# Two alternating sets of bf16 part buffers for the split of the edge attributes before the stack table is built

A Trainium2 kernel in raw Bass, reviewed for correctness before it was run.

## The reference

~~~python
import numpy as np
import jax
import jax.numpy as jnp
def _softmax(x, axis=-1):
    return jax.nn.softmax(x, axis=axis)
def _gelu(x):
    return jax.nn.gelu(x, approximate=True)
def _silu(x):
    return jax.nn.silu(x)
def _sigmoid(x):
    return jax.nn.sigmoid(x)
def _layernorm(x, axis=-1, eps=1e-05):
    m = jnp.mean(x, axis=axis, keepdims=True)
    v = jnp.var(x, axis=axis, keepdims=True)
    return (x - m) / jnp.sqrt(v + eps)
def _scatter_add(tgt, idx, src, axis=0):
    return tgt.at[idx].add(src)
def _segment_sum(src, seg, n):
    return jax.ops.segment_sum(src, seg, n)
kernel_name = 'mk_gnn_resnorm_d4_gnn_r32_164522'
def setup_inputs(seed: int=0):
    np.random.seed(seed)
    _w = jnp.asarray
    def _rec_inputs():
        import jax
        import jax.numpy as jnp
        _gk = jax.random.key(seed)
        x = -0.000125 + 0.9999 * jax.random.normal(jax.random.fold_in(_gk, 1), (4096, 256), jnp.float32)
        src = jax.random.randint(jax.random.fold_in(_gk, 2), (65536,), 0, 4096, jnp.int32)
        dst = jnp.minimum((4096 * jax.random.uniform(jax.random.fold_in(_gk, 3), (65536,)) ** 2.0).astype(jnp.int32), 131071)
        _o = jnp.argsort(dst, stable=True)
        src = src[_o]
        dst = dst[_o]
        edge_attr_16 = 0.000241658 + 0.999772 * jax.random.normal(jax.random.fold_in(_gk, 12), (65536, 16), jnp.float32)
        edge_weight = jax.random.uniform(jax.random.fold_in(_gk, 14), (65536,), jnp.float32, 0.0, 1)
        return (x, src, dst, edge_attr_16, edge_weight)
    x, src, dst, edge_attr_16, edge_weight = _rec_inputs()
    def _L0_gnn_setup():
        import jax, jax.numpy as jnp
        import numpy as np
        N = 4096
        E = 16384
        G = 128
        D = 256
        L = 5
        FE = 16
        EPS = 1e-05
        key = jax.random.key(seed)
        ks = jax.random.split(key, 24)
        s = 0.05
        x = jax.random.normal(ks[0], (N, D), jnp.float32)
        edge_index = jax.random.randint(ks[1], (2, E), 0, N, jnp.int32)
        edge_attr = jax.random.normal(ks[2], (E, FE), jnp.float32)
        batch = jnp.repeat(jnp.arange(G, dtype=jnp.int32), N // G)
        We = jax.random.normal(ks[3], (L, FE, D), jnp.float32) * s
        be = jnp.zeros((L, D), jnp.float32)
        W1 = jax.random.normal(ks[4], (L, D, 2 * D), jnp.float32) * s
        b1 = jnp.zeros((L, 2 * D), jnp.float32)
        W2 = jax.random.normal(ks[5], (L, 2 * D, D), jnp.float32) * s
        b2 = jnp.zeros((L, D), jnp.float32)
        bn_g = jnp.ones((L, D), jnp.float32)
        bn_b = jnp.zeros((L, D), jnp.float32)
        bn_m = jax.random.normal(ks[6], (L, D), jnp.float32) * 0.1
        bn_v = jax.random.uniform(ks[7], (L, D), jnp.float32, 0.5, 1.5)
        Wv1 = jax.random.normal(ks[8], (L - 1, D, D), jnp.float32) * s
        bv1 = jnp.zeros((L - 1, D), jnp.float32)
        vn_g = jnp.ones((L - 1, D), jnp.float32)
        vn_b = jnp.zeros((L - 1, D), jnp.float32)
        vn_m = jax.random.normal(ks[9], (L - 1, D), jnp.float32) * 0.1
        vn_v = jax.random.uniform(ks[10], (L - 1, D), jnp.float32, 0.5, 1.5)
        Wv2 = jax.random.normal(ks[11], (L - 1, D, D), jnp.float32) * s
        bv2 = jnp.zeros((L - 1, D), jnp.float32)
        vn_emb0 = jnp.zeros((D,), jnp.float32)
        return dict(x=x, edge_index=edge_index, edge_attr=edge_attr, batch=batch, vn_emb0=vn_emb0, We=We, be=be, W1=W1, b1=b1, W2=W2, b2=b2, bn_g=bn_g, bn_b=bn_b, bn_m=bn_m, bn_v=bn_v, Wv1=Wv1, bv1=bv1, vn_g=vn_g, vn_b=vn_b, vn_m=vn_m, vn_v=vn_v, Wv2=Wv2, bv2=bv2)
    _L0_gnn_all = _L0_gnn_setup()
    _L0_gnn_in = {k: v for k, v in _L0_gnn_all.items() if k in ('vn_emb0', 'We', 'be', 'W1', 'b1', 'W2', 'b2', 'bn_g', 'bn_b', 'bn_m', 'bn_v', 'Wv1', 'bv1', 'vn_g', 'vn_b', 'vn_m', 'vn_v', 'Wv2', 'bv2')}
    del _L0_gnn_all
    def _L1_gnn_setup():
        import jax, jax.numpy as jnp
        import numpy as np
        N, E, C = (50000, 25000, 256)
        EPS = 1e-05
        key = jax.random.key(seed)
        ks = jax.random.split(key, 6)
        s = 1.0 / np.sqrt(C)
        return {'x': jax.random.normal(ks[0], (N, C), jnp.float32), 'edge_weight': jax.random.uniform(ks[1], (E,), jnp.float32), 'W_rel': jax.random.normal(ks[2], (C, C), jnp.float32) * s, 'b_rel': jnp.zeros((C,), jnp.float32), 'W_root': jax.random.normal(ks[3], (C, C), jnp.float32) * s, 'gamma': jnp.ones((C,), jnp.float32), 'beta': jnp.zeros((C,), jnp.float32), 'edge_index': jax.random.randint(ks[4], (2, E), 0, N, jnp.int32), 'batch': jnp.zeros((N,), jnp.int32)}
    _L1_gnn_all = _L1_gnn_setup()
    _L1_gnn_in = {k: v for k, v in _L1_gnn_all.items() if k in ('W_rel', 'b_rel', 'W_root', 'gamma', 'beta')}
    del _L1_gnn_all
    def _L2_gnn_setup():
        import jax, jax.numpy as jnp
        import numpy as np
        N = 50000
        E = 25000
        IN = 256
        H = 8
        C = 32
        NEG_SLOPE = 0.2
        key = jax.random.key(seed)
        k0, k1, k2, k3, k4 = jax.random.split(key, 5)
        x = jax.random.normal(k0, (N, IN), jnp.float32)
        edge_index = jax.random.randint(k1, (2, E), 0, N, dtype=jnp.int64)
        W = jax.random.normal(k2, (IN, H * C), jnp.float32) / np.sqrt(IN).astype(np.float32)
        att_src = jax.random.normal(k3, (H, C), jnp.float32) * 0.1
        att_dst = jax.random.normal(k4, (H, C), jnp.float32) * 0.1
        bias = jnp.zeros((H * C,), jnp.float32)
        return {'x': x, 'edge_index': edge_index, 'W': W, 'att_src': att_src, 'att_dst': att_dst, 'bias': bias}
    _L2_gnn_all = _L2_gnn_setup()
    _L2_gnn_in = {k: v for k, v in _L2_gnn_all.items() if k in ('W', 'att_src', 'att_dst', 'bias')}
    del _L2_gnn_all
    def _L3_gnn_setup():
        import jax, jax.numpy as jnp
        import numpy as np
        N_NODES = 50000
        def _gcn_conv(h, src, dst, norm, W, b, n_nodes):
            h = h @ W
            msg = h[src] * norm[:, None]
            out = jax.ops.segment_sum(msg, dst, num_segments=n_nodes)
            return out + b
        key = jax.random.key(seed)
        ks = jax.random.split(key, 9)
        d = 256
        E = 25000
        inp = {'x': jax.random.normal(ks[0], (N_NODES, d), dtype=jnp.float32), 'edge_index': jax.random.randint(ks[1], (2, E), 0, N_NODES, dtype=jnp.int64)}
        scale = 1.0 / np.sqrt(d)
        for i in range(3):
            inp[f'W{i + 1}'] = jax.random.normal(ks[2 + 2 * i], (d, d), dtype=jnp.float32) * scale
            inp[f'b{i + 1}'] = jnp.zeros((d,), dtype=jnp.float32)
        return inp
    _L3_gnn_all = _L3_gnn_setup()
    _L3_gnn_in = {k: v for k, v in _L3_gnn_all.items() if k in ('W1', 'b1', 'W2', 'b2', 'W3', 'b3')}
    del _L3_gnn_all
    return {'x': x, 'src': src, 'dst': dst, 'edge_attr_16': edge_attr_16, 'edge_weight': edge_weight, 'L0_gnn_vn_emb0': _L0_gnn_in['vn_emb0'], 'L0_gnn_We': _L0_gnn_in['We'], 'L0_gnn_be': _L0_gnn_in['be'], 'L0_gnn_W1': _L0_gnn_in['W1'], 'L0_gnn_b1': _L0_gnn_in['b1'], 'L0_gnn_W2': _L0_gnn_in['W2'], 'L0_gnn_b2': _L0_gnn_in['b2'], 'L0_gnn_bn_g': _L0_gnn_in['bn_g'], 'L0_gnn_bn_b': _L0_gnn_in['bn_b'], 'L0_gnn_bn_m': _L0_gnn_in['bn_m'], 'L0_gnn_bn_v': _L0_gnn_in['bn_v'], 'L0_gnn_Wv1': _L0_gnn_in['Wv1'], 'L0_gnn_bv1': _L0_gnn_in['bv1'], 'L0_gnn_vn_g': _L0_gnn_in['vn_g'], 'L0_gnn_vn_b': _L0_gnn_in['vn_b'], 'L0_gnn_vn_m': _L0_gnn_in['vn_m'], 'L0_gnn_vn_v': _L0_gnn_in['vn_v'], 'L0_gnn_Wv2': _L0_gnn_in['Wv2'], 'L0_gnn_bv2': _L0_gnn_in['bv2'], 'L1_gnn_W_rel': _L1_gnn_in['W_rel'], 'L1_gnn_b_rel': _L1_gnn_in['b_rel'], 'L1_gnn_W_root': _L1_gnn_in['W_root'], 'L1_gnn_gamma': _L1_gnn_in['gamma'], 'L1_gnn_beta': _L1_gnn_in['beta'], 'L2_gnn_W': _L2_gnn_in['W'], 'L2_gnn_att_src': _L2_gnn_in['att_src'], 'L2_gnn_att_dst': _L2_gnn_in['att_dst'], 'L2_gnn_bias': _L2_gnn_in['bias'], 'L3_gnn_W1': _L3_gnn_in['W1'], 'L3_gnn_b1': _L3_gnn_in['b1'], 'L3_gnn_W2': _L3_gnn_in['W2'], 'L3_gnn_b2': _L3_gnn_in['b2'], 'L3_gnn_W3': _L3_gnn_in['W3'], 'L3_gnn_b3': _L3_gnn_in['b3']}
def reference(x, src, dst, edge_attr_16, edge_weight, L0_gnn_vn_emb0, L0_gnn_We, L0_gnn_be, L0_gnn_W1, L0_gnn_b1, L0_gnn_W2, L0_gnn_b2, L0_gnn_bn_g, L0_gnn_bn_b, L0_gnn_bn_m, L0_gnn_bn_v, L0_gnn_Wv1, L0_gnn_bv1, L0_gnn_vn_g, L0_gnn_vn_b, L0_gnn_vn_m, L0_gnn_vn_v, L0_gnn_Wv2, L0_gnn_bv2, L1_gnn_W_rel, L1_gnn_b_rel, L1_gnn_W_root, L1_gnn_gamma, L1_gnn_beta, L2_gnn_W, L2_gnn_att_src, L2_gnn_att_dst, L2_gnn_bias, L3_gnn_W1, L3_gnn_b1, L3_gnn_W2, L3_gnn_b2, L3_gnn_W3, L3_gnn_b3):
    import jax
    import jax.numpy as jnp
    def _L0_gnn_ref(x, edge_index, edge_attr, batch, vn_emb0, We, be, W1, b1, W2, b2, bn_g, bn_b, bn_m, bn_v, Wv1, bv1, vn_g, vn_b, vn_m, vn_v, Wv2, bv2):
        import jax, jax.numpy as jnp
        import numpy as np
        N = 4096
        E = 16384
        G = 128
        D = 256
        L = 5
        FE = 16
        EPS = 1e-05
        src, dst = (edge_index[0], edge_index[1])
        vn = jnp.tile(vn_emb0[None, :], (G, 1))
        h = x
        for l in range(L):
            h_in = h + vn[batch]
            emsg = jax.nn.relu(h_in[src] + edge_attr @ We[l] + be[l])
            agg = jax.ops.segment_sum(emsg, dst, num_segments=N)
            t = h_in + agg
            t = jax.nn.relu(t @ W1[l] + b1[l]) @ W2[l] + b2[l]
            t = (t - bn_m[l]) * (bn_g[l] * jax.lax.rsqrt(bn_v[l] + EPS)) + bn_b[l]
            if l < L - 1:
                t = jax.nn.relu(t)
            h = t + h_in
            if l < L - 1:
                vt = jax.ops.segment_sum(h_in, batch, num_segments=G) + vn
                z = vt @ Wv1[l] + bv1[l]
                z = (z - vn_m[l]) * (vn_g[l] * jax.lax.rsqrt(vn_v[l] + EPS)) + vn_b[l]
                z = jax.nn.relu(z) @ Wv2[l] + bv2[l]
                vn = vn + z
        return h
    def _L1_gnn_ref(x, edge_weight, W_rel, b_rel, W_root, gamma, beta, edge_index, batch):
        import jax, jax.numpy as jnp
        import numpy as np
        N, E, C = (50000, 25000, 256)
        EPS = 1e-05
        src, dst = (edge_index[0], edge_index[1])
        msg = x[src] * edge_weight[:, None]
        agg = jax.ops.segment_sum(msg, dst, num_segments=x.shape[0])
        out = agg @ W_rel.T + b_rel + x @ W_root.T
        mean = out.mean(axis=0)
        var = out.var(axis=0)
        out = (out - mean) * jax.lax.rsqrt(var + EPS) * gamma + beta
        out = jax.nn.relu(out)
        out = jax.nn.relu(out + x)
        return out
    def _L2_gnn_ref(x, edge_index, W, att_src, att_dst, bias):
        import jax, jax.numpy as jnp
        import numpy as np
        N = 50000
        E = 25000
        IN = 256
        H = 8
        C = 32
        NEG_SLOPE = 0.2
        n = x.shape[0]
        loops = jnp.arange(n, dtype=edge_index.dtype)
        ei = jnp.concatenate([edge_index, jnp.stack([loops, loops], axis=0)], axis=1)
        src, dst = (ei[0], ei[1])
        h = (x @ W).reshape(n, H, C)
        a_src = jnp.sum(h * att_src, axis=-1)
        a_dst = jnp.sum(h * att_dst, axis=-1)
        alpha = jax.nn.leaky_relu(a_src[src] + a_dst[dst], NEG_SLOPE)
        amax = jax.ops.segment_max(alpha, dst, num_segments=n)
        amax = jnp.where(jnp.isfinite(amax), amax, 0.0)
        ex = jnp.exp(alpha - amax[dst])
        denom = jax.ops.segment_sum(ex, dst, num_segments=n)
        coef = ex / (denom[dst] + 1e-16)
        msg = h[src] * coef[:, :, None]
        out = jax.ops.segment_sum(msg, dst, num_segments=n)
        return out.reshape(n, H * C) + bias
    def _L3_gnn_ref(x, edge_index, W1, b1, W2, b2, W3, b3):
        import jax, jax.numpy as jnp
        import numpy as np
        N_NODES = 50000
        def _gcn_conv(h, src, dst, norm, W, b, n_nodes):
            h = h @ W
            msg = h[src] * norm[:, None]
            out = jax.ops.segment_sum(msg, dst, num_segments=n_nodes)
            return out + b
        n = x.shape[0]
        loop = jnp.arange(n, dtype=edge_index.dtype)
        src = jnp.concatenate([edge_index[0], loop])
        dst = jnp.concatenate([edge_index[1], loop])
        deg = jax.ops.segment_sum(jnp.ones_like(dst, dtype=x.dtype), dst, num_segments=n)
        dinv = jnp.where(deg > 0, jax.lax.rsqrt(deg), 0.0)
        norm = dinv[src] * dinv[dst]
        h = _gcn_conv(x, src, dst, norm, W1, b1, n)
        h = jax.nn.relu(h)
        h = _gcn_conv(h, src, dst, norm, W2, b2, n)
        h = jax.nn.relu(h)
        h = _gcn_conv(h, src, dst, norm, W3, b3, n)
        return h
    edge_index = jnp.stack([src, dst])
    batch0 = jnp.zeros((4096,), jnp.int32)
    x = _layernorm(x + _L0_gnn_ref(x, edge_index, edge_attr_16, batch0, L0_gnn_vn_emb0, L0_gnn_We, L0_gnn_be, L0_gnn_W1, L0_gnn_b1, L0_gnn_W2, L0_gnn_b2, L0_gnn_bn_g, L0_gnn_bn_b, L0_gnn_bn_m, L0_gnn_bn_v, L0_gnn_Wv1, L0_gnn_bv1, L0_gnn_vn_g, L0_gnn_vn_b, L0_gnn_vn_m, L0_gnn_vn_v, L0_gnn_Wv2, L0_gnn_bv2), axis=-1)
    x = _layernorm(x + _L1_gnn_ref(x, edge_weight, L1_gnn_W_rel, L1_gnn_b_rel, L1_gnn_W_root, L1_gnn_gamma, L1_gnn_beta, edge_index, batch0), axis=-1)
    x = _layernorm(x + _L2_gnn_ref(x, edge_index, L2_gnn_W, L2_gnn_att_src, L2_gnn_att_dst, L2_gnn_bias), axis=-1)
    x = _layernorm(x + _L3_gnn_ref(x, edge_index, L3_gnn_W1, L3_gnn_b1, L3_gnn_W2, L3_gnn_b2, L3_gnn_W3, L3_gnn_b3), axis=-1)
    return x
_drawn_inputs = setup_inputs
def setup_inputs(seed=0):
    import zlib
    import numpy as np
    out = dict(_drawn_inputs(seed))
    spreads = {'L0_gnn_vn_emb0': (0.0, 0.1),
     'L0_gnn_be': (0.0, 0.8),
     'L0_gnn_b1': (0.0, 0.8),
     'L0_gnn_b2': (0.0, 0.8),
     'L0_gnn_bn_g': (1.0, 0.2),
     'L0_gnn_bn_b': (0.0, 0.8),
     'L0_gnn_bv1': (0.0, 0.8),
     'L0_gnn_vn_g': (1.0, 0.2),
     'L0_gnn_vn_b': (0.0, 0.8),
     'L0_gnn_bv2': (0.0, 0.8),
     'L1_gnn_b_rel': (0.0, 0.8),
     'L1_gnn_gamma': (1.0, 0.566),
     'L1_gnn_beta': (0.0, 0.1),
     'L2_gnn_bias': (0.0, 0.1),
     'L3_gnn_b1': (0.0, 0.1),
     'L3_gnn_b2': (0.0, 0.1),
     'L3_gnn_b3': (0.0, 0.1)}
    factors = {'edge_attr_16': 8.0,
     'edge_weight': 2.668,
     'L0_gnn_We': 8.0,
     'L0_gnn_bn_m': 8.0,
     'L0_gnn_vn_m': 8.0,
     'L1_gnn_W_root': 5.554,
     'L2_gnn_att_src': 4.32,
     'L2_gnn_att_dst': 8.0}
    for name, (base, spread) in spreads.items():
        noise = np.random.default_rng([zlib.crc32(name.encode()), seed]).standard_normal(out[name].shape)
        drawn = base * np.exp(spread * noise) if base else spread * noise
        out[name] = jnp.asarray(drawn.astype(out[name].dtype))
    for name, factor in factors.items():
        out[name] = (out[name] * factor).astype(out[name].dtype)
    return out
~~~

## The kernel before

This version failed with a data race:

~~~text
RaceCondition: Single-core race (core 0)
WRITE(tab) without proper synchronization with prior op READ(tab) which is DVE instruction #43, but this WRITE is only synchronized with DVE instructions through #42.
Prior Instruction I-357 : DVE TensorCopy wait:S[split_step]>=5 out=[dt.bfloat16@tT_set:[[1024, 128], [128, 8], [1, 48]]] in=[dt.bfloat16@tab_set:[[1056, 128], [16, 8], [0, 3], [1, 16]]] 
Current Instruction I-360 : DVE TensorCopy out=[dt.bfloat16@tab_set:[[1056, 128], [1, 128]]] in=[dt.float32@AGG_set+128:[[8480, 128], [1, 128]]]  update:S[split_step]++1
~~~

Parts that the change does not touch are left out, as marked.

~~~python
import numpy as np
import concourse.bass as bass
from concourse import mybir
from contextlib import ExitStack
F32 = mybir.dt.float32
I32 = mybir.dt.int32
ALU = mybir.AluOpType
ACT = mybir.ActivationFunctionType
AX = mybir.AxisListType
P = 128
N = 4096
D = 256
E = 65536
FE = 16
L = 5
DH = 2 * D
HEADS = 8
C = D // HEADS
NB = N // P
NT = E // P
U = 8
NO = NT // U
OB = 4
NG = NO // OB
RING = OB * U
MT = P // 8
GR = RING // MT
PARTS = P // FE
GW = D + HEADS
AW = D + HEADS + 1
RW = AW + 3
EPS = 1e-5
BIG = 1e38
BF16 = mybir.dt.bfloat16
PLAIN, MESSAGE, WEIGHTED, ATTEND = range(4)
DVE, PE = mybir.EngineType.DVE, mybir.EngineType.PE
def build(nc, x, src, dst, edge_attr, edge_weight, vn_emb0, We, be, W1, b1, W2, b2, bn_g, bn_b, bn_m, bn_v,
# ... lines 38 to 40 left out
    with ctx:
        def sb(name, shape, dt=F32):
            return ctx.enter_context(nc.sbuf_tensor(name, shape, dt))
        def pb(name, shape):
            return ctx.enter_context(nc.psum_tensor(name, shape, F32))
        def sem(name):
            return ctx.enter_context(nc.semaphore(name))
        node_table = nc.dram_tensor("node_table", [N, D], F32, kind="Internal").ap()
        att_table = nc.dram_tensor("att_table", [N, GW], F32, kind="Internal").ap()
        score_table = nc.dram_tensor("score_table", [N, HEADS], F32, kind="Internal").ap()
        target_table = nc.dram_tensor("target_table", [N, 2 * HEADS], F32, kind="Internal").ap()
        stack_table = nc.dram_tensor("stack_table", [NO * P, U * P], BF16, kind="Internal").ap()
        range_scratch = nc.dram_tensor("range_scratch", [NO, 2], I32, kind="Internal").ap()
        H = sb("H", [P, NB * D])
        AGG = sb("AGG", [P, NB * AW])
        Y = sb("Y", [P, NB * D])
# ... lines 57 to 60 left out
        S = sb("S", [P, U, P])
# ... lines 62 to 316 left out
        def max_pass(k):
            with nc.Block() as block:
# ... lines 319 to 360 left out
                def _(dve):
# ... lines 362 to 368 left out
                    GT, DT = GTp[:, P:2 * P], DTp[:, P:2 * P]
# ... lines 370 to 447 left out
        def node_phase(m, pre, post, hidden=False, second=False, bias=False, store=None, st=0, pool_post=None,
# ... lines 449 to 451 left out
            def free(b):
                return NB * m + b + 1
            def rest(b, q, hb):
                pass
            with nc.Block() as block:
                @block.sync
                def _(sp):
                    if loads:
                        loads(sp)
                    def put(b, q, hb):
                        sp.wait_ge(tab_ready, NB * st + b + 1)
                        store(sp, b, q).then_inc(stored[q], 16)
# ... lines 464 to 469 left out
                def _(pool):
                    def add(b, q, hb):
                        pool.wait_ge(o_used, ready(b))
                        pool.wait_ge(stored[q], 16 * ((NB // 2) * st + hb + 1))
                        pool_post(pool, b, q).then_inc(tab_ready, 1)
                    if pool_post:
                        staged(pool, add)
                @block.vector
                def _(dve):
                    def before(b, q, hb):
                        dve.wait_ge(t_done, free(b))
                        pre(dve, b, q).then_inc(t_in, 1)
                    def after(b, q, hb):
                        dve.wait_ge(o_done, ready(b))
                        if store and not pool_post:
                            dve.wait_ge(stored[q], 16 * ((NB // 2) * st + hb + 1))
                        post(dve, b, q).then_inc(o_used, 1)
                        if store and not pool_post:
                            dve.drain().then_inc(tab_ready, 1)
                    if hidden:
                        staged(dve, before, rest, after)
                    else:
                        staged(dve, before, after)
                @block.tensor
                def _(pe):
                    def turn(b, q, hb):
                        pe.wait_ge(t_in, ready(b))
                        pe.wait_ge(t_copied, free(b))
                        for f in range(2):
                            ins = nc.tensor.transpose(turned[q][:, P * f:P * f + P],
                                                      tin[:, q, P * f:P * f + P], ident[:, :])
                        if second:
                            for f in range(2):
                                ins = nc.tensor.transpose(turned[q][:, D + P * f:D + P * f + P],
                                                          tin2[:, q, P * f:P * f + P], ident[:, :])
                        ins.then_inc(t_done, 1)
                    def hid(b, q, hb):
                        pe.wait_ge(t_copied, ready(b))
                        pe.wait_ge(hid_relu, free(b))
                        for j in range(4):
                            for f in range(2):
                                ins = nc.tensor.matmul(psE[:, 512 * q + P * j:512 * q + P * j + P],
                                                       w1_sb[:, f, P * j:P * j + P], tT[:, q, P * f:P * f + P],
                                                       start=(f == 0), stop=(f == 1))
                        ins.then_inc(hid_done, 1)
                    def result(b, q, hb):
                        pe.wait_ge(hid_relu if hidden else t_copied, ready(b))
                        pe.wait_ge(o_used, free(b))
                        terms = ([(hT[:, q, P * j:P * j + P], w2_sb[:, j, :]) for j in range(4)] if hidden else
                                 [(tT[:, q, P * f:P * f + P], wa_sb[:, f, :]) for f in range(2)])
                        if second:
                            terms += [(tT2[:, q, P * f:P * f + P], wb_sb[:, f, :]) for f in range(2)]
                        if bias:
                            terms.append((ones[0:1, :], bias_row[0:1, :]))
                        for n, (a, w) in enumerate(terms):
                            ins = nc.tensor.matmul(result_of(q), a, w,
                                                   start=(n == 0), stop=(n == len(terms) - 1))
                        ins.then_inc(o_done, 1)
                    if hidden:
                        staged(pe, turn, hid, result)
                    else:
                        staged(pe, turn, result)
                        pe.sem_inc(hid_done, NB)
                @block.scalar
                def _(act):
                    def copy(b, q, hb):
                        act.wait_ge(t_done, ready(b))
                        act.wait_ge(hid_done if hidden else o_done, free(b))
                        ins = nc.scalar.copy(tT[:, q, :], turned[q][:, 0:D])
                        if second:
                            ins = nc.scalar.copy(tT2[:, q, :], turned[q][:, D:2 * D])
                        ins.then_inc(t_copied, 1)
                    def relu(b, q, hb):
                        act.wait_ge(hid_done, ready(b))
                        act.wait_ge(o_done, free(b))
                        for j in range(4):
                            ins = nc.scalar.activation(hT[:, q, P * j:P * j + P],
                                                       psE[:, 512 * q + P * j:512 * q + P * j + P],
                                                       ACT.Relu, bias=b1_col[:, j:j + 1])
                        ins.then_inc(hid_relu, 1)
                    if hidden:
                        staged(act, copy, relu)
                    else:
                        staged(act, copy)
        def on_vector(steps):
            with nc.Block() as block:
                @block.vector
                def _(dve):
                    for step in steps:
                        step()
                        dve.drain()
        def on_scalar(steps):
            with nc.Block() as block:
                @block.scalar
                def _(act):
                    for step in steps:
                        step()
                        act.drain()
        def on_tensor(steps):
            with nc.Block() as block:
                @block.tensor
                def _(pe):
                    for step in steps:
                        step()
        def blk(t, b, w=D, pitch=D):
            return t[:, bass.ds(b * pitch, w)] if not isinstance(b, int) else t[:, b * pitch:b * pitch + w]
        def whole(t, w=D, pitch=D):
            return t[:, 0:NB * pitch].rearrange("p (b f) -> p b f", f=pitch)[:, :, 0:w]
        def over(row, nb=NB):
            return row.unsqueeze(1).to_broadcast([P, nb, D])
        def dma_block(*copies):
            with nc.Block() as block:
                @block.sync
                def _(sp):
                    copy_in(sp, block_copied, block_count, *copies)
        block_copied = sem("block_copied")
        block_count = [0]
        def copy_in(sp, s, count, *copies):
            for o, i in copies:
                sp.dma_start(o, i).then_inc(s, 16)
            count[0] += 16 * len(copies)
            sp.wait_ge(s, count[0])
        node_view = node_table.rearrange("(b p) f -> p b f", p=P)
        dma_block((src_i[:, :].rearrange("p (h u) -> p h u", u=U), src.rearrange("(h p u) -> p h u", p=P, u=U)),
                  (dst_i[:, :].rearrange("p (h u) -> p h u", u=U), dst.rearrange("(h p u) -> p h u", p=P, u=U)),
                  (weight[:, :].rearrange("p (h u) -> p h u", u=U),
                   edge_weight.rearrange("(h p u) -> p h u", p=P, u=U)),
                  (whole(H), x.rearrange("(b p) f -> p b f", p=P)),
                  (vn[:, :], row_bcast(vn_emb0)))
        iota_t = AGG[:, 0:P].bitcast(I32)
        start_t = AGG[:, P:P + NB].bitcast(I32)
        with nc.Block() as block:
            @block.gpsimd
            def _(pool):
                nc.gpsimd.iota(iota_t, pattern=[[1, P]], base=0, channel_multiplier=0)
                nc.gpsimd.iota(start_t, pattern=[[P, NB]], base=0, channel_multiplier=0)
                nc.gpsimd.iota(iota_i[:, :], pattern=[[1, P]], base=0, channel_multiplier=-1)
            @block.tensor
            def _(pe):
                pe.reg_mov(npe, 0)
                pe.sem_inc(octet_free, OB)
                pe.sem_inc(onehot_used, U)
                pe.sem_inc(encoded, OB * U)
                pe.sem_inc(unit_added, U)
                pe.sem_inc(pre_added, U)
                pe.sem_inc(scoresT, GR)
                pe.sem_inc(stored[0], 16)
                pe.sem_inc(stored[1], 16)
                for s in (t_in, t_done, t_copied, hid_done, hid_relu, o_done, o_used):
                    pe.sem_inc(s, 2)
            @block.vector
            def _(dve):
                dve.reg_mov(nd, 0)
                nc.vector.memset(ones[:, :], 1.0)
                nc.vector.memset(eps[:, :], EPS)
                nc.vector.memset(ring[:, :, AW - 1:AW], 1.0)
                nc.vector.tensor_copy(dst_f[:, :], dst_i[:, :])
        blk_t = AGG[:, N:N + NT].bitcast(I32)
        on_vector([
            lambda: nc.vector.tensor_copy(iota[:, :], iota_t),
            lambda: nc.vector.tensor_copy(block_start[:, :], start_t),
            lambda: nc.vector.tensor_scalar(ident[:, :], iota_i[:, :], 0.0, None, ALU.is_equal),
            lambda: nc.vector.tensor_scalar(blk_t, dst_i[:, :], P.bit_length() - 1, None, ALU.arith_shift_right),
            lambda: nc.vector.tensor_reduce(small[:, 0:NO], blk_t.rearrange("p (h u) -> p h u", u=U), AX.X, ALU.min),
            lambda: nc.vector.tensor_reduce(small[:, NO:2 * NO], blk_t.rearrange("p (h u) -> p h u", u=U),
                                            AX.X, ALU.max),
        ])
        on_tensor([lambda: nc.tensor.transpose(psT[0:NO, 0:P], small[:, 0:NO], ident[:, :]),
                   lambda: nc.tensor.transpose(psT[0:NO, P:2 * P], small[:, NO:2 * NO], ident[:, :])] +
                  [(lambda c=c: nc.tensor.transpose(psE[:, P * c:P * c + P], dst_f[:, P * c:P * c + P], ident[:, :]))
                   for c in range(NT // P)])
        on_vector([
            lambda: nc.vector.tensor_reduce(spans[:, 0:1], psT[0:NO, 0:P], AX.X, ALU.min),
            lambda: nc.vector.tensor_reduce(spans[:, 1:2], psT[0:NO, P:2 * P], AX.X, ALU.max),
            lambda: nc.vector.tensor_tensor(spans[:, 1:2], spans[:, 1:2], spans[:, 0:1], ALU.subtract),
            lambda: nc.vector.tensor_scalar_add(spans[:, 1:2], spans[:, 1:2], 1.0),
            lambda: nc.vector.tensor_copy(spans_i[:, :], spans[:, :]),
            lambda: nc.vector.tensor_copy(AGG[:, 0:NT], psE[:, 0:NT]),
            lambda: nc.vector.tensor_tensor(
                AGG[:, NT:2 * NT].rearrange("p (c e) -> p c e", e=P)[:, :, 0:P - 1],
                AGG[:, 0:NT].rearrange("p (c e) -> p c e", e=P)[:, :, 0:P - 1],
                AGG[:, 0:NT].rearrange("p (c e) -> p c e", e=P)[:, :, 1:P], ALU.is_gt),
            lambda: nc.vector.tensor_reduce(
                small[:, 0:NT // P], AGG[:, NT:2 * NT].rearrange("p (c e) -> p c e", e=P)[:, :, 0:P - 1],
                AX.X, ALU.max),
            lambda: nc.vector.tensor_reduce(small2[:, 0:1], small[:, 0:NT // P], AX.X, ALU.max),
        ])
        on_tensor([lambda: nc.tensor.transpose(psT[0:1, 0:P], small2[:, 0:1], ident[:, :])])
        on_vector([
            lambda: nc.vector.tensor_reduce(small2[0:1, 0:1], psT[0:1, 0:P], AX.X, ALU.max),
            lambda: nc.vector.tensor_copy(unsorted_i[:, :], small2[0:1, 0:1]),
        ])
        dma_block((range_scratch, spans_i[:, :]),
                  (AGG[:, 0:NO * P].rearrange("p (h v) -> p h v", v=P),
                   edge_attr.rearrange("(h p u) f -> p h (u f)", p=P, u=U)))
        dma_block((span_row[:, :], range_scratch.rearrange("h c -> (h c)").unsqueeze(0)))
        with nc.Block() as block:
            @block.gpsimd
            def _(pool):
                nc.gpsimd.iota(iota_i[:, 0:1], pattern=[[0, 1]], base=0, channel_multiplier=1)
        slot = small2[:, 0:1]
        on_vector([
            lambda: nc.vector.tensor_scalar(iota_i[:, 1:2], iota_i[:, 0:1], FE.bit_length() - 1, None,
                                            ALU.arith_shift_right),
            lambda: nc.vector.tensor_copy(slot, iota_i[:, 1:2]),
            lambda: nc.vector.tensor_scalar(wpart[:, 0:1], slot, 0.0, None, ALU.is_equal),
            lambda: nc.vector.tensor_scalar(wpart[:, 1:2], slot, 1.0, None, ALU.is_equal),
            lambda: nc.vector.tensor_scalar(wpart[:, 2:3], slot, 2.0, None, ALU.is_equal)] + [
            step for s_ in range(3, PARTS) for step in (
                lambda s_=s_: nc.vector.tensor_scalar(small2[:, 1:2], slot, float(s_), None, ALU.is_equal),
                lambda s_=s_: nc.vector.tensor_tensor(wpart[:, s_ % 3:s_ % 3 + 1], wpart[:, s_ % 3:s_ % 3 + 1],
                                                      small2[:, 1:2], ALU.add))])
        hi, mid, lo3 = (hT[:, 0, P * n:P * n + P] for n in range(3))
        parts_b = tab[:, :, :].rearrange("p a b -> p (a b)").bitcast(BF16)
        hb, mb, lb = (parts_b[:, P * n:P * n + P] for n in range(3))
        nat = tT[:, :, :].rearrange("p a b -> p (a b)").bitcast(BF16)
        turned_b = [psE[:, 1024 * q:1024 * q + 512].bitcast(BF16) for q in range(2)]
        stk_made, stk_turned, stk_copied = sem("stk_made"), sem("stk_turned"), sem("stk_copied")
        stk_out = [sem("stk_out0"), sem("stk_out1")]
        split_step = sem("split_step")
        ident_b = sb("ident_b", [P, P], BF16)
        on_vector([lambda: nc.vector.tensor_copy(ident_b[:, :], ident[:, :])])
        with nc.Block() as block:
            @block.vector
            def _(dve):
                for h in range(NO):
                    ea = AGG[:, P * h:P * h + P]
                    n = [0]
                    def then(ins):
                        n[0] += 1
                        ins.then_inc(split_step, 1)
                        dve.wait_ge(split_step, 5 * h + n[0])
                    then(nc.vector.tensor_copy(hb, ea))
                    then(nc.vector.tensor_tensor(mid, ea, hb, ALU.subtract))
                    then(nc.vector.tensor_copy(mb, mid))
                    then(nc.vector.tensor_tensor(lo3, mid, mb, ALU.subtract))
                    then(nc.vector.tensor_copy(lb, lo3))
                    if h:
                        dve.wait_ge(stk_turned, h)
                    for part, s0, s1 in ((hb, 0, 3), (mb, 3, 6), (lb, 6, PARTS)):
                        ins = nc.vector.tensor_copy(
                            nat.rearrange("p (u s f) -> p u s f", u=U, f=FE)[:, :, s0:s1, :],
                            part.rearrange("p (u f) -> p u f", u=U).unsqueeze(2).to_broadcast(
                                [P, U, s1 - s0, FE]))
                    ins.then_inc(stk_made, 1)
            @block.tensor
            def _(pe):
                for h in range(NO):
                    pe.wait_ge(stk_made, h + 1)
                    if h >= 2:
                        pe.wait_ge(stk_copied, h - 1)
                    for u in range(U):
                        ins = nc.tensor.transpose(turned_b[h % 2][:, P * u:P * u + P], nat[:, P * u:P * u + P],
                                                  ident_b[:, :])
                    ins.then_inc(stk_turned, 1)
            @block.scalar
            def _(act):
                for h in range(NO):
                    act.wait_ge(stk_turned, h + 1)
                    if h >= 2:
                        act.wait_ge(stk_out[h % 2], 16 * (h // 2))
                    nc.scalar.copy(stk[:, h % 2, :], turned_b[h % 2]).then_inc(stk_copied, 1)
            @block.sync
            def _(sp):
                for h in range(NO):
                    sp.wait_ge(stk_copied, h + 1)
                    sp.dma_start(stack_table[P * h:P * h + P, :], stk[:, h % 2, :]).then_inc(stk_out[h % 2], 16)
                for q in range(2):
                    sp.wait_ge(stk_out[q], 16 * (NO // 2))
        def load_we(sp, s, value, l):
            for g in range(PARTS):
                sp.dma_start(we_rep[FE * g:FE * g + FE, :], at(We, l)).then_inc(s, 16)
            sp.dma_start(be_row[:, :], row_bcast(at(be, l))).then_inc(s, 16)
            sp.wait_ge(s, value)
            sp.sem_inc(loads_seen, 1)
        def split_we():
            a, b_, c = hT[:, 0, 0:D], hT[:, 0, D:2 * D], hT[:, 1, 0:D]
            ab, bb = (hT[:, 1, D:D + P].bitcast(BF16), hT[:, 1, D + P:2 * D].bitcast(BF16))
            on_vector([
                lambda: nc.vector.tensor_copy(ab, we_rep[:, :]),
                lambda: nc.vector.tensor_tensor(b_, we_rep[:, :], ab, ALU.subtract),
                lambda: nc.vector.tensor_copy(bb, b_),
                lambda: nc.vector.tensor_tensor(c, b_, bb, ALU.subtract),
                lambda: nc.vector.tensor_scalar(a, ab, wpart[:, 0:1], None, ALU.mult),
                lambda: nc.vector.scalar_tensor_tensor(a, bb, wpart[:, 1:2], a, ALU.mult, ALU.add),
                lambda: nc.vector.scalar_tensor_tensor(we_stk[:, :], c, wpart[:, 2:3], a, ALU.mult, ALU.add),
            ])
        def at(t, l):
            return t[bass.ds(l, 1)].squeeze(0) if not isinstance(l, int) else t[l]
        we_loaded = sem("we_loaded")
        with nc.Block() as block:
            @block.sync
            def _(sp):
                load_we(sp, we_loaded, 16 * (PARTS + 1), 0)
        split_we()
        on_vector([
            lambda: nc.vector.tensor_tensor(whole(H), whole(H), over(vn[:, :]), ALU.add),
            lambda: nc.vector.tensor_tensor(whole(AGG), whole(H), over(be_row[:, :]), ALU.add),
        ])
        dma_block((node_view, whole(AGG)))
        layer_loaded = sem("layer_loaded")
        v_pe, v_dve, v_act = sem("v_pe"), sem("v_dve"), sem("v_act")
        ROWS = 8
        def layer(l, last_layer):
            def loads(sp):
                n = 0
                for o, i in ([(w1_sb[:, :, :], at(W1, l).rearrange("(f p) n -> p f n", p=P)),
                              (w2_sb[:, :, :], at(W2, l).rearrange("(f p) n -> p f n", p=P)),
                              (rows[:, 0, :], row_bcast(at(bn_v, l))), (rows[:, 1, :], row_bcast(at(bn_g, l))),
                              (rows[:, 2, :], row_bcast(at(bn_m, l))), (rows[:, 3, :], row_bcast(at(bn_b, l))),
                              (rows[:, 4, :], row_bcast(at(b2, l)))] +
                             [(b1_col[:, j:j + 1], at(b1, l)[P * j:P * j + P].unsqueeze(1)) for j in range(4)]):
                    sp.dma_start(o, i).then_inc(layer_loaded, 16)
                    n += 1
                def seen(sp):
                    sp.wait_ge(layer_loaded, 16 * n * (l + 1))
                    sp.sem_inc(loads_seen, 1)
                return seen
            edge_pass(MESSAGE, l, l, loads)
            if not last_layer:
                with nc.Block() as block:
                    @block.sync
                    def _(sp):
                        virtual_loads(sp, l)
                    @block.tensor
                    def _(pe):
                        for b in range(NB):
                            ins = nc.tensor.matmul(psV[:, 0:D], ones[:, :], H[:, D * b:D * b + D],
                                                   start=(b == 0), stop=(b == NB - 1))
            on_scalar([lambda: nc.scalar.activation(rows[:, 0, :], rows[:, 0, :], ACT.Sqrt, bias=eps[:, 0:1])] +
                      ([] if last_layer else
                       [lambda: nc.scalar.activation(vrows[:, 0, :], vrows[:, 0, :], ACT.Sqrt, bias=eps[:, 0:1])]))
            on_vector([
                lambda: nc.vector.reciprocal(rows[:, 0, :], rows[:, 0, :]),
                lambda: nc.vector.tensor_tensor(scale_row[:, :], rows[:, 0, :], rows[:, 1, :], ALU.mult),
                lambda: nc.vector.tensor_tensor(bias_row[:, :], rows[:, 4, :], rows[:, 2, :], ALU.subtract),
                lambda: nc.vector.tensor_tensor(bias_row[:, :], bias_row[:, :], scale_row[:, :], ALU.mult),
                lambda: nc.vector.tensor_tensor(bias_row[:, :], bias_row[:, :], rows[:, 3, :], ALU.add),
                lambda: nc.vector.tensor_tensor(w2_sb[:, :, :], w2_sb[:, :, :], over(scale_row[:, :], 4), ALU.mult),
            ])
            if not last_layer:
                on_vector([
                    lambda: nc.vector.reciprocal(vrows[:, 0, :], vrows[:, 0, :]),
                    lambda: nc.vector.tensor_tensor(scale_row[:, :], vrows[:, 0, :], vrows[:, 1, :], ALU.mult),
                    lambda: nc.vector.tensor_tensor(vrows[:, 2, :], vrows[:, 4, :], vrows[:, 2, :], ALU.subtract),
                    lambda: nc.vector.tensor_tensor(vrows[:, 2, :], vrows[:, 2, :], scale_row[:, :], ALU.mult),
                    lambda: nc.vector.tensor_tensor(vrows[:, 2, :], vrows[:, 2, :], vrows[:, 3, :], ALU.add),
                    lambda: nc.vector.tensor_tensor(tin[:, 0, :], psV[:, 0:D], vn[:, :], ALU.add),
                ])
                on_tensor([(lambda f=f: nc.tensor.transpose(psT[:, P * f:P * f + P], tin[:, 0, P * f:P * f + P],
                                                            ident[:, :])) for f in range(2)])
                on_vector([lambda: nc.vector.tensor_copy(tT[:, 0, :], psT[:, 0:D])])
                on_tensor([(lambda f=f: nc.tensor.matmul(psO[:, 0:D], tT[:, 0, P * f:P * f + P], wa_sb[:, f, :],
                                                         start=(f == 0), stop=(f == 1))) for f in range(2)])
                on_vector([
                    lambda: nc.vector.tensor_tensor(tin[:, 0, :], psO[:, 0:D], scale_row[:, :], ALU.mult),
                    lambda: nc.vector.tensor_tensor(tin[:, 0, :], tin[:, 0, :], vrows[:, 2, :], ALU.add),
                    lambda: nc.vector.tensor_scalar(tin[:, 0, :], tin[:, 0, :], 0.0, None, ALU.max),
                ])
                on_tensor([(lambda f=f: nc.tensor.transpose(psT[:, P * f:P * f + P], tin[:, 0, P * f:P * f + P],
                                                            ident[:, :])) for f in range(2)])
                on_vector([lambda: nc.vector.tensor_copy(tT[:, 0, :], psT[:, 0:D])])
                on_tensor([(lambda f=f: nc.tensor.matmul(psO[:, 0:D], tT[:, 0, P * f:P * f + P], wb_sb[:, f, :],
                                                         start=(f == 0), stop=(f == 1))) for f in range(2)])
                on_vector([
                    lambda: nc.vector.tensor_tensor(vn[:, :], psO[:, 0:D], vn[:, :], ALU.add),
                    lambda: nc.vector.tensor_tensor(vn[:, :], vn[:, :], vrows[:, 5, :], ALU.add),
                ])
            def pre(dve, b, q):
                return nc.vector.tensor_tensor(tin[:, q, :], blk(H, b), blk(AGG, b, D, agg_pitch), ALU.add)
            def post(dve, b, q):
                h = blk(H, b)
                if last_layer:
                    return nc.vector.tensor_tensor(blk(AGG, b, D, agg_pitch), result_of(q), h, ALU.add)
                nc.vector.scalar_tensor_tensor(h, result_of(q), 0.0, h, ALU.max, ALU.add)
                dve.drain()
                return nc.vector.tensor_tensor(h, h, vn[:, :], ALU.add)
            def table_rows(pool, b, q):
                return nc.gpsimd.tensor_tensor(tab[:, q, 0:D], blk(H, b), be_row[:, :], ALU.add)
            def store(sp, b, q):
                return sp.dma_start(node_rows(b), tab[:, q, 0:D])
            if last_layer:
                node_phase(l, pre, post, hidden=True, bias=True)
            else:
                with nc.Block() as block:
                    @block.sync
                    def _(sp):
                        load_we(sp, we_loaded, 16 * (PARTS + 1) * (l + 2), l + 1)
                split_we()
                node_phase(l, pre, post, hidden=True, bias=True, store=store, st=l, pool_post=table_rows)
        agg_pitch = AW
        def node_rows(b):
            return node_table[bass.ds(b * P, P), :] if not isinstance(b, int) else node_table[b * P:b * P + P, :]
        vrows = Y[:, 0:6 * D].rearrange("p (r f) -> p r f", f=D)
        tin2 = sb("tin2", [P, 2, D])
        virtual_loaded = sem("virtual_loaded")
        def virtual_loads(sp, l):
            n = 0
            for o, i in [(wa_sb[:, :, :], at(Wv1, l).rearrange("(f p) n -> p f n", p=P)),
                         (wb_sb[:, :, :], at(Wv2, l).rearrange("(f p) n -> p f n", p=P)),
                         (vrows[:, 0, :], row_bcast(at(vn_v, l))), (vrows[:, 1, :], row_bcast(at(vn_g, l))),
                         (vrows[:, 2, :], row_bcast(at(vn_m, l))), (vrows[:, 3, :], row_bcast(at(vn_b, l))),
                         (vrows[:, 4, :], row_bcast(at(bv1, l))), (vrows[:, 5, :], row_bcast(at(bv2, l)))]:
                sp.dma_start(o, i).then_inc(virtual_loaded, 16)
                n += 1
            sp.wait_ge(virtual_loaded, 16 * n * (l + 1))
            sp.sem_inc(loads_seen, 1)
        with nc.Fori(0, L - 1) as l:
            layer(l, False)
        layer(L - 1, True)
        def layer_norm():
            with nc.Block() as block:
                @block.vector
                def _(dve):
                    with dve.Fori(0, NB // 2) as j:
                        for q in range(2):
                            b = 2 * j + q
                            nc.vector.bn_stats(flat(stats[:, :, :])[:, bass.ds(b * 6, 6)],
                                               AGG[:, bass.ds(b * AW, D)])
                    dve.drain()
                    for b in range(NB):
                        nc.vector.bn_aggr(mv[:, b, :], stats[:, b, :])
            on_scalar([lambda: nc.scalar.activation(rstd[:, :], mv[:, :, 1:2].rearrange("p b o -> p (b o)"),
                                                    ACT.Sqrt, bias=eps[:, 0:1])])
            with nc.Block() as block:
                @block.vector
                def _(dve):
                    nc.vector.reciprocal(rstd[:, :], rstd[:, :])
# ... lines 898 to 1034 left out
_INS = ["x", "src", "dst", "edge_attr_16", "edge_weight", "L0_gnn_vn_emb0", "L0_gnn_We", "L0_gnn_be", "L0_gnn_W1",
# ... lines 1036 to 1040 left out
def kernel(**inputs):
# ... lines 1042 to 1045 left out
    for name in _INS:
        a = np.ascontiguousarray(inputs[name])
        arrays[f"in_{name}"] = a
        args.append(nc.dram_tensor(f"in_{name}", a.shape, mybir.dt.from_np(a.dtype), kind="ExternalInput").ap())
    args.append(nc.dram_tensor("out_dram", [N, D], F32, kind="ExternalOutput").ap())
# ... lines 1051 to 1054 left out
~~~

## The change

The setup loop splits each fp32 block of edge attributes into three bf16 parts, replicates them into `nat`, transposes them on the PE and stores the result in `stack_table`. The parts live in the idle `tab` buffer. With the set chosen by `h % 2`, a trip can write its parts while the replicating copies of the trip before may still be reading theirs. The existing handshake with the PE then covers the reuse two trips later, with no extra wait on the vector queue.

~~~diff
--- before.py
+++ after.py
@@ -680,9 +680,8 @@
                 lambda s_=s_: nc.vector.tensor_tensor(wpart[:, s_ % 3:s_ % 3 + 1], wpart[:, s_ % 3:s_ % 3 + 1],
                                                       small2[:, 1:2], ALU.add))])
         hi, mid, lo3 = (hT[:, 0, P * n:P * n + P] for n in range(3))
         parts_b = tab[:, :, :].rearrange("p a b -> p (a b)").bitcast(BF16)
-        hb, mb, lb = (parts_b[:, P * n:P * n + P] for n in range(3))
         nat = tT[:, :, :].rearrange("p a b -> p (a b)").bitcast(BF16)
         turned_b = [psE[:, 1024 * q:1024 * q + 512].bitcast(BF16) for q in range(2)]
         stk_made, stk_turned, stk_copied = sem("stk_made"), sem("stk_turned"), sem("stk_copied")
         stk_out = [sem("stk_out0"), sem("stk_out1")]
@@ -693,8 +692,9 @@
             @block.vector
             def _(dve):
                 for h in range(NO):
                     ea = AGG[:, P * h:P * h + P]
+                    hb, mb, lb = (parts_b[:, P * (3 * (h % 2) + n):P * (3 * (h % 2) + n) + P] for n in range(3))
                     n = [0]
                     def then(ins):
                         n[0] += 1
                         ins.then_inc(split_step, 1)
~~~

## The check

The check is the build for the chip, then a run in the instruction-level simulator with its race detector on. The run must end, and the outputs must be finite and agree with the reference within bounds. The ways it can end:

A. it passes
B. a data race: two accesses to the same memory (SBUF, PSUM or DRAM) that nothing orders, a PSUM bank conflict among them
C. a semaphore race: a wait that different increments can meet, or an increment or clear that is not ordered with a wait and can change what the wait sees
D. deadlock or hang: instructions wait on each other for ever, whether the build finds the cycle, the simulator stops, or the run times out
E. NaN or inf turns up in an output or on the way
F. wrong values: finite, but they differ from the reference by more than the check allows
G. a read of memory that was never written or still holds another tile's data, or an access out of bounds
H. the build refuses the kernel: no space, an operand or instruction that the hardware rules do not allow, or a check of the builder such as low-precision accumulation
I. the chip stops the program with an error

## The review, before the run

**Part buffers `hb`, `mb`, `lb` (highest risk).** DVE writes them in steps 1, 3 and 5 and reads them in the three copies into `nat`. Those copies run after the last `then` wait and DVE does not wait on them directly. Program order alone does not help: the tool message shows the detector flagging a same-engine write after read. The Trainium skill's page "VectorE: DVE Perf Modes" likewise says that the gap between DVE operations is no fence.

- Trip 1 now writes columns 384 to 767 of `parts_b`, while trip 0's copies read columns 0 to 383. The two ranges are disjoint.
- Trip 2 writes columns 0 to 383 again. By then DVE has passed trip 1's `dve.wait_ge(stk_turned, h)` with value 1.
- PE raises `stk_turned` to 1 only after `pe.wait_ge(stk_made, h + 1)`, also with value 1. Trip 0's last copy (`lb`) makes that increment.
- The message counts DVE progress as "through #42", so ordering on the `lb` copy also covers the `hb` and `mb` copies before it.
- In general, trip h reuses the set of trip h-2, and trip h-1 waited for `stk_turned >= h-1`, which covers trips 0 to h-2. This holds for every h from 2 to 63.

**Bounds.** The message gives `tab` a pitch of 1056 bf16 elements. The last slice ends at 128 * 6 = 768, so it fits. Every start is a multiple of 256 bytes.

**Python scope.** The generator is unpacked at once, so it takes the current `h`. Its own `n` does not collide with `n = [0]`. The build-level `hb, mb, lb` are gone; the shown code uses those names otherwise only as parameters in `node_phase`.

**`mid` and `lo3` in `hT`.** `mid` is read last in step 4 and `lo3` in step 5. Each step is followed by `dve.wait_ge(split_step, 5 * h + n[0])`. There are five increments per trip and all are waited on, so the next trip's writes are ordered.

**`nat` (all of `tT`).** Slots 0:3, 3:6 and 6:8 cover its 1024 elements, so PE reads nothing unwritten. Trip h overwrites it after `stk_turned >= h`, when PE has finished trip h-1. The same chain orders write after write.

**PSUM `turned_b`.** The two halves are `psE` columns 0:512 and 1024:1536, 2 KiB each and 4 KiB apart. PE writes half h % 2 after `stk_copied >= h-1`, so ACT has finished trip h-2. ACT reads a half only after `stk_turned >= h+1`. In the overlap PE and ACT use different halves, and DVE touches no PSUM in this block. The transposes are bf16 to bf16 with unit step and even length, and they never accumulate.

**`stk` and the stores.** ACT reuses slot h % 2 after `stk_out[h % 2] >= 16 * (h // 2)`, which is the store of trip h-2. Each semaphore has one store in flight at a time. The final waits ask for 16 * 32 = 512 on each, matching 32 stores each.

**Deadlock.** DVE trip h needs PE trip h-1, PE needs ACT two trips back, and ACT needs the store two trips back. Every edge points to an earlier trip or an earlier stage, so there is no cycle.

**Values.** The values and their order in `nat` are unchanged. Edge parts go by slot // 3 and weight parts by slot % 3 through `wpart`. Eight of the nine products are kept and only low times low is dropped. `split_we` drains after every step.

**Later use.** `tab` is next used in later blocks, after the block boundary that other buffers in this kernel already rely on.

**Least trust.** The earlier run stopped at the second trip of this loop, so its failure says nothing about the code behind it. The edge pass that reads `stack_table` is mostly not shown. In the changed block, the place that leans on the longest chain is the DVE to PE to DVE ordering that protects a set two trips later. It closes with one whole trip of distance.

A 0.79, B 0.08, C 0.02, D 0.02, E 0.01, F 0.05, G 0.01, H 0.01, I 0.01.

Forecast: A

## The result

The version passed the check.

## Why

**The part buffers.** The failed run places the old fault exactly. I-357 reads `tab` at offset 0 with `wait:S[split_step]>=5`, so it is the `hb` copy into `nat` of trip 0. I-360 reads `AGG_set+128`, so it is `tensor_copy(hb, ea)` of trip 1.

Between them stand only trip 0's `mb` and `lb` copies. DVE had last waited for step 5 of trip 0, which is the tool's "through #42". The read was #43, so nothing waited for it.

With two sets, trip 1 writes bf16 columns 384 to 767 while the trip 0 copies read columns 0 to 383. Trip 2 returns to columns 0 to 383. By then DVE has passed `dve.wait_ge(stk_turned, h)` in trip 1 with the value 1.

PE gives that increment only after `pe.wait_ge(stk_made, h + 1)`, also with the value 1. Trip 0 raises `stk_made` through `ins.then_inc(stk_made, 1)` on its last copy. The chain runs DVE, PE, DVE, and holds for each h from 2 to 63. It is not the only order: trip 1's `split_step` waits need increments from DVE instructions that come after trip 0's copies, so counted by instruction number they cover those reads too.

Only the `lb` copy carries the increment. The message counts DVE by instruction number, and the pass agrees that ordering on the last copy covers the `hb` and `mb` copies before it.

The two versions shown differ only in these buffers. The first stopped with the race and the second passed, so the pair decides that the separation into sets removes the reported race.

**Slips that would break it (not run).** Sets only one part apart, as in `P * (h % 2 + n)`, would put trip 1's `hb` on trip 0's `mb`, which may still be read. A wait relaxed to `h - 1` would let trip 1 pass on 0, so DVE could overwrite `nat` while PE still transposes it. The part buffers would, by the count above, still be ordered by trip 1's `split_step` waits.

**`mid` and `lo3`.** They keep one buffer each. Their last readers are steps 4 and 5, and both are followed by `dve.wait_ge(split_step, 5 * h + n[0])`. Five increments a trip meet five waits. Dropping the wait after step 5 would leave the write of `lb` unordered with the copy into `nat` that reads it in the same trip.

**Bounds.** The pitch in the message is 1056 bf16 elements, and the last slice ends at 768. A third set would need 1152 and would not fit.

**`nat`, PSUM and `stk`.** These handshakes are unchanged. `nat` is protected by `stk_turned >= h`, each half of `turned_b` by `stk_copied >= h - 1`, and each `stk` slot by `stk_out[h % 2] >= 16 * (h // 2)`. The last waits ask for 16 * 32 = 512, and 32 stores on each semaphore give 512.

**What is not settled.** No run isolates the wait on `stk_turned` from the `split_step` waits of the trip between, so which of the two orders the detector used for the reuse two trips later is not shown. The pass covers what ran of the parts of the kernel that are not printed, but says nothing about how much margin they have. How much the second set gains over one more wait in each trip was not measured.

## On a chip

The pass does not show how these engines behave under dense completion increments: the Trainium skill's page "VectorE: DVE Perf Modes" names a trn2 fault in which high-rate increments from one engine can deadlock another, and this loop increments from DVE, PE, ACT and the DMA. Nothing shown says that the simulator models it, and no chip run is shown.

## The review in hindsight

The forecast was right. A sound step was "trip h reuses the set of trip h-2, and trip h-1 waited for `stk_turned >= h-1`, which covers trips 0 to h-2". It did not stop at the trip 0 against trip 1 pair in the error, but followed the reuse one trip further, where a two-set scheme can still fail.

It also asked whether one increment on the `lb` copy covers the two copies before it, and answered from the way the message counts DVE instructions. The pass agrees with that reading.

The 0.08 left on a data race and 0.05 on wrong values were fair reserves, since the earlier run had stopped at trip 1 of this loop and had shown nothing about the code behind it. One gap remains: the review did not see that the `split_step` waits of trip h-1, by the same count of DVE instructions, already order the reuse, so the part buffers do not depend on the chain through PE alone.

## What to carry to other kernels

When a buffer is doubled to remove a write-after-read race, check the reuse two trips later as well as the neighbouring trips: name the wait that the writer has passed by then and the increment that the last reader feeds into it. Order between DVE instructions needs such a wait or an explicit drain too; the detector here refused a DVE write after a DVE read. Check that the sets are disjoint and fit the row, and that temporaries left single have their last read waited for.
